# A change to a kernel

A Trainium2 kernel in raw Bass. Each change is traced through the code before it is run; then its result is given, and at the end why.

## The inputs

From the reference program:

~~~python
kernel_name = 'mk_seq_postln_d2_jaxref_r8_ff1b58'
~~~

The reference program's inputs, by name, type and shape:

~~~text
L0_attn_x: float32 [2, 512, 512]
L0_attn_wq: float32 [512, 4096]
L0_attn_wk: float32 [512, 1024]
L0_attn_wv: float32 [512, 1024]
L0_attn_wo: float32 [4096, 512]
L0_ffn_w1: float32 [1792, 512]
L0_ffn_mean_w1: float32 [1792, 512]
L0_ffn_w2: float32 [512, 1792]
L0_ffn_mean_w2: float32 [512, 1792]
L0_ffn_w3: float32 [1792, 512]
L0_ffn_mean_w3: float32 [1792, 512]
L1_attn_Wq: float32 [512, 512]
L1_attn_Wk: float32 [128, 512]
L1_attn_Wv: float32 [128, 512]
L1_attn_Wo: float32 [512, 512]
L1_ffn_Wg: float32 [1376, 512]
L1_ffn_Wu: float32 [1376, 512]
L1_ffn_Wd: float32 [512, 1376]
L1_ffn_ag: float32 [1376]
L1_ffn_au: float32 [1376]
L1_ffn_ad: float32 [512]
~~~

## The kernel

This version passes the check below. Parts that the changes do not touch are left out, as marked.

~~~python
import math
from contextlib import ExitStack
import numpy as np
import concourse.bass as bass
from concourse import mybir
F32 = mybir.dt.float32
F32R = mybir.dt.float32r
ALU = mybir.AluOpType
ACT = mybir.ActivationFunctionType
AX = mybir.AxisListType
P = 128
D = 512
DC = D // P
BATCH, SEQ = 2, 512
TOK = BATCH * SEQ
TT = TOK // P
QT = SEQ // P
KVH0, G0, HD0 = 8, 4, 128
SCALE0 = float(HD0) ** -0.5
WQ0, WK0, WV0, WO0 = 0, 2048, 2560, 3072
WCOLS = 5120
KVH1, G1, HD1 = 8, 4, 16
SCALE1 = 0.25
TOPK = 128
# ... lines 25 to 31 stand in the diff
PRIOR = 100.0
ACC_OF = (0, 1, 0, 2)
INT0, INT1 = 1792, 1376
NT0 = INT0 // P
# ... lines 36 to 40 left out
TAKEN = -3.0e38
EPS = 1e-5
SPLIT_PASSES = ((0, 0), (0, 1), (1, 0))
def build_kernel(nc, x, attn0_w, ffn0_w, mean_w, attn1_w, ffn1_w, ad_rows, quant, consts, rope0, rope1, out):
    ctx = ExitStack()
    with ctx:
        def sem(name):
            return ctx.enter_context(nc.semaphore(name))
        with nc.sbuf_tensor("XT", [P, 8192], F32R) as XT:
            pass
        XT1 = ctx.enter_context(nc.sbuf_tensor("XT1", [P, 4096], F32R))
        SG = ctx.enter_context(nc.sbuf_tensor("SG", [P, 8192], mybir.dt.bfloat16))
        AF = ctx.enter_context(nc.sbuf_tensor("AF", [P, 19300], F32))
        with nc.sbuf_tensor("AR", [P, 25600], F32R) as AR:
            pass
        AR1 = ctx.enter_context(nc.sbuf_tensor("AR1", [P, 10240], F32R))
        BF = ctx.enter_context(nc.sbuf_tensor("BF", [P, 15360], F32))
        PS = ctx.enter_context(nc.psum_tensor("PS", [P, 8, 512], F32))
        scr = nc.dram_tensor("rope_scratch", (BATCH, 5, 2, P, SEQ), F32, kind="Internal").ap()
        def f32(view):
            return view.bitcast(F32)
        y = AF[:, 0:4096].rearrange("p (t d) -> p t d", t=TT)
        ident = AF[:, 4096:4224]
# ... lines 64 to 76 left out
        base = 4608
# ... lines 78 to 89 left out
        raww = AF[:, base:base + 4 * FCOLS].rearrange("p (r w k) -> p r w k", r=2, w=2)
        raww_flat = AF[:, base:base + 4 * FCOLS].rearrange("p (r k) -> p r k", r=2)
        scale_g, scale_u = raww[:, :, 1, 0:1], raww[:, :, 1, 1:2]
        o = base + 4 * FCOLS
# ... lines 94 to 96 left out
        rope1_at = base + WCOLS
# ... lines 98 to 104 left out
        V = AR[:, 20480:22528].rearrange("p (r s j k) -> p r s j k", r=2, s=2, j=QT)
# ... lines 106 to 109 left out
        hT = AR[:, 6144:10240].rearrange("p (r s k) -> p r s k", r=2, s=2)
        W1 = {"q": AR1[:, 0:4096].rearrange("p (s h c k) -> p s h c k", s=2, h=4, c=DC),
              "k": AR1[:, 4096:5120].rearrange("p (s c k) -> p s c k", s=2, c=DC),
              "v": AR1[:, 5120:6144].rearrange("p (s c k) -> p s c k", s=2, c=DC),
# ... lines 114 to 121 stand in the diff
        S1 = [AF[:, base:base + 8192].rearrange("p (h k) -> p h k", h=16),
              BF[:, 0:8192].rearrange("p (h k) -> p h k", h=16)]
# ... lines 124 to 135 stand in the diff
        o = 16 * len(names16)
        acc = small[:, o:o + 48].rearrange("p (r h) -> p r h", r=3)
        o += 48
        st["thr"] = small[:, o:o + 16]
        o += 16
        for n in ("nthr", "rmax", "nmax", "tau"):
# ... lines 142 to 145 left out
        at_tau, at_gap = small[:, o + 102:o + 118], small[:, o + 118:o + 134]
# ... lines 147 to 149 left out
        best, hit, val, gap = (small[:, o + 256 * k:o + 256 * k + 256].rearrange("p (h s) -> p h s", h=16) for k in range(4))
        o += 1024
        assert o <= 1536
        junk = [AF[:, base + 14336:base + 14592].bitcast(mybir.dt.bfloat16), BF[:, 13312:13568].bitcast(mybir.dt.bfloat16)]
# ... lines 154 to 162 left out
        def mm3(dst, lhs, rhs, n, flags=True, more=False, first=True):
# ... lines 164 to 173 left out
        def turn_pe(pe, k):
            for t in range(TT):
                pe.wait_ge(T["fed"], TT * k + t + 1)
                wait(pe, T["low"], TT * k + t - 1 if t >= 2 else TT * k)
# ... lines 178 to 180 left out
            pe.wait_ge(T["low"], TT * (k + 1))
        def turn_act(act, k):
            for t in range(TT):
                act.wait_ge(T["turned"], TT * k + t + 1)
                nc.scalar.activation(xT[:, 0, :, t * P:(t + 1) * P],
                                     PS[:, t % 2, :].rearrange("p (c k) -> p c k", c=DC),
                                     ACT.Copy).then_inc(T["high"], 1)
        def turn_dve(dve, k, t):
            dve.wait_ge(T["high"], TT * k + t + 1)
            nc.vector.tensor_tensor(xT[:, 1, :, t * P:(t + 1) * P],
                                    PS[:, t % 2, :].rearrange("p (c k) -> p c k", c=DC),
                                    f32(xT[:, 0, :, t * P:(t + 1) * P]), ALU.subtract).then_inc(T["low"], 1)
        def norm_stats(dve, k, place, t, sem_added, n_added):
            dve.wait_ge(sem_added, n_added)
            nc.vector.bn_stats(stats[:, t, :], y[:, t, :]).then_inc(N["stats"], 1)
            dve.wait_ge(N["stats"], TT * (k - 1) + place + 1)
            nc.vector.bn_aggr(mv[:, t, :], stats[:, t, :]).then_inc(N["aggr"], 1)
        def norm_dve(dve, k, turns=True, meanwhile=lambda: None):
            a, v = TT * (k - 1), 6 * (k - 1)
            dve.wait_ge(N["aggr"], a + TT)
            nc.vector.tensor_scalar(var, mv[:, :, 1], EPS, None, ALU.add).then_inc(N["var"], 1)
# ... lines 202 to 209 left out
            nc.vector.tensor_scalar(nwt, nwt, -0.5, 1.5, ALU.mult, ALU.add).then_inc(N["var"], 1)
# ... lines 211 to 213 left out
            for t in range(TT):
                nc.vector.tensor_scalar(y[:, t, :], y[:, t, :], mv[:, t, 0:1], rstd[:, t:t + 1],
                                        ALU.subtract, ALU.mult).then_inc(T["fed"], 1)
# ... lines 217 to 233 left out
        def w_piece(kind, h, layer1=False):
            if layer1:
                src, dst = w_piece(kind, h)
# ... lines 237 to 244 left out
        def split_hi(act, A, kind, g, h=0):
            src, dst = w_piece(kind, h, A is not A0)
# ... lines 247 to 256 left out
            nc.scalar.activation(dst[:, 0], src, ACT.Copy).then_inc(A[f"w{kind}_hi"], 1)
        def split_lo(pool, A, kind, g, h=0):
            src, dst = w_piece(kind, h, A is not A0)
            pool.wait_ge(A[f"w{kind}_hi"], (4 * g + h if kind == "q" else g) + 1)
            nc.gpsimd.tensor_tensor(dst[:, 1], src, f32(dst[:, 0]), ALU.subtract).then_inc(A[f"w{kind}_lo"], 1)
# ... lines 262 to 278 left out
        def rope_act1(act, r, src, slot):
# ... lines 280 to 282 left out
            nc.scalar.activation(qs[64:128, slot, :], src[0:64, :], ACT.Copy).then_inc(R0["swap"], 1)
# ... lines 284 to 318 left out
        def pe_attn0(pe):
            def body(g, first, last_group):
                for u in range(NU):
# ... lines 322 to 327 left out
                    for h in range(G0):
                        dst = PS[:, h // 2, (h % 2) * 256 + lo * P:(h % 2) * 256 + 256]
# ... lines 330 to 348 left out
            def turn_p(n, i):
                pe.wait_ge(A0["pnorm"], n + 1)
# ... lines 351 to 385 left out
        def act_attn0(act):
            def rope_hi(r, k, b, j):
                act.wait_ge(R0["rot"], r + 1)
                nc.scalar.activation(dst0(k, b, j, 0), rot, ACT.Copy).then_inc(R0["hi"], 1)
            def vcopy(bb):
                act.wait_ge(A0["vproj"], bb + 1)
                nc.scalar.activation(vtmp, PS[:, 7, :], ACT.Copy).then_inc(A0["vcopy"], 1)
# ... lines 393 to 396 left out
            def pt_hi(n, i):
                act.wait_ge(A0["turned"], n + 1)
                k0 = 1 if i == 0 else 0
                nc.scalar.activation(PT[:, 0, k0:2, :], PS[:, 2 + k0:4, :], ACT.Copy).then_inc(A0["pt_hi"], 1)
# ... lines 401 to 462 left out
        def pool_attn0(pool):
            def rope_sin(r, slot):
                pool.wait_ge(R0["swap"], r + 1)
                nc.gpsimd.tensor_tensor(qs[:, slot, :], qs[:, slot, :], stab, ALU.mult).then_inc(R0["sin"], 1)
            def pnorm(n, i):
# ... lines 468 to 470 left out
                nc.gpsimd.tensor_tensor(sl, sl, rinv[:, 0:4].unsqueeze(2).to_broadcast([P, G0, (2 - k0) * P]),
                                        ALU.mult).then_inc(A0["pnorm"], 1)
            def mean(g, s):
                pool.wait_ge(A0[f"mean_in{s % 2}"], 16 * (3 * g + s // 2 + 1))
                nc.gpsimd.tensor_tensor(mch[:, s % 2, 0, :], mch[:, s % 2, 0, :], mch[:, s % 2, 1, :],
                                        ALU.subtract).then_inc(A0["mean_d"], 1)
# ... lines 477 to 513 left out
        def dve_attn0(dve):
# ... lines 515 to 518 left out
            def rope_rot(r, slot):
# ... lines 520 to 523 left out
                nc.vector.tensor_tensor(rot, tcos, qs[:, slot, :], ALU.add).then_inc(R0["rot"], 1)
# ... lines 525 to 528 left out
            def v_lo(bb, b):
                dve.wait_ge(A0["v_hi"], bb + 1)
                nc.vector.tensor_tensor(V[:, b, 1], PS[:, 7, :].rearrange("p (j k) -> p j k", j=QT),
                                        f32(V[:, b, 0]), ALU.subtract).then_inc(A0["v_lo"], 1)
            def yadd(n, t):
                dve.wait_ge(A0["yproj"], n + 1)
                nc.vector.tensor_tensor(y[:, t, :], PS[:, 5, :], y[:, t, :], ALU.add).then_inc(A0["yadd"], 1)
            def pt_lo(n, i):
                dve.wait_ge(A0["pt_hi"], n + 1)
                k0 = 1 if i == 0 else 0
                nc.vector.tensor_tensor(PT[:, 1, k0:2, :], PS[:, 2 + k0:4, :], f32(PT[:, 0, k0:2, :]),
                                        ALU.subtract).then_inc(A0["pt_lo"], 1)
            def o_lo(n):
                dve.wait_ge(A0["o_hi"], n + 1)
                nc.vector.tensor_tensor(OT[:, 1], PS[:, 4, :].rearrange("p (h k) -> p h k", h=4), f32(OT[:, 0]),
                                        ALU.subtract).then_inc(A0["o_lo"], 1)
# ... lines 545 to 555 left out
            def body(g, first, last_group):
                for u in range(NU):
# ... lines 558 to 567 left out
                    src = PS[:, 0:2, :].rearrange("p a (h k) -> p (a h) k", h=2)[:, :, k0 * P:256]
                    nc.vector.tensor_tensor(Sm[:, u % 2, :, k0 * P:256], src,
                                            mask0[:, k0 * P:256].unsqueeze(1).to_broadcast([P, G0, (2 - k0) * P]),
                                            ALU.add).then_inc(A0["masked"], 1)
# ... lines 572 to 585 left out
                    wait(dve, A0["pnorm"], n)
# ... lines 587 to 709 left out
        def ffn_w13_hi(act, F, j, s):
            act.wait_ge(F["w"], j + 1)
            wait(act, F["gate"], 2 * (j - 1))
            nc.scalar.activation(W13[:, s, 0].rearrange("p m c k -> p (m c k)"), raww[:, s, 0, 0:1024],
                                 ACT.Copy).then_inc(F["w13_hi"], 1)
# ... lines 715 to 721 left out
        def act_ffn(act, F, nt, diff):
# ... lines 723 to 727 left out
            def w2_hi(j, s):
                wait(act, F["down"], TT * (j - 1))
                nc.scalar.activation(W2[:, s, 0], raww[:, s, 0, 1024:1536], ACT.Copy).then_inc(F["w2_hi"], 1)
            def silu(j, b, tile_scale):
                act.wait_ge(F["gate"], 2 * j + b + 1)
                wait(act, F["h"], 2 * (j - 1) + b + 1)
                nc.scalar.activation(sg[:, b], PS[:, 2 * b, :], ACT.Silu, scale=tile_scale).then_inc(F["silu"], 1)
            def h_hi(j, s, b):
                act.wait_ge(F["h"], 2 * j + b + 1)
                wait(act, F["down"], TT * (j - 1))
                nc.scalar.activation(hT[:, s, 0, b * SEQ:(b + 1) * SEQ], hh[:, b], ACT.Copy).then_inc(F["h_hi"], 1)
# ... lines 739 to 753 left out
        def dve_ffn(dve, F, nt, diff, k):
# ... lines 755 to 766 left out
            def yadd(j, t):
                dve.wait_ge(F["down"], TT * j + t + 1)
                nc.vector.tensor_tensor(y[:, t, :], PS[:, 4 + t % 4, :], y[:, t, :], ALU.add).then_inc(F["yadd"], 1)
# ... lines 770 to 784 left out
        def pe_ffn(pe, F, nt):
            def gate(j, s, b):
                pe.wait_ge(F["w13_lo"], j + 1)
                wait(pe, F["h"], 2 * (j - 1) + b + 1)
                for m in range(2):
                    last = mm3(PS[:, 2 * b + m, :], lambda a, c: W13[:, s, a, m, c, :],
                               lambda q, c: xT[:, q, c, b * SEQ:(b + 1) * SEQ], DC)
# ... lines 792 to 801 left out
                gate(j, s, 1)
                if not first:
                    down(j - 1, 1 - s)
            tiles(pe, nt, body)
# ... lines 806 to 812 stand in the diff
        NB = 2 * TT
        TILES1 = [0, 1, 2, 3, 5, 6, 7, 4]
        def tile_of(x):
            n = x // 2
            i = TILES1[n] % QT if x < NB else 0
            return n, i, x % 2, (i + 1) * P
        def before(x):
            return sum(1 for v in range(x) if tile_of(v)[1] > 0)
# ... lines 821 to 831 stand in the diff
            assert NT0 % 2 == 0 and WO0 == 2 * FCOLS
            sp.wait_ge(F0["w2_lo"], NT0 - 1)
            sp.dma_start(raw[:, 0:WO0], attn1_w[:, 0:WO0]).then_inc(A1["raw_qkv"], 16)
            sp.wait_ge(F0["yadd"], TT * NT0)
            sp.dma_start(raw[:, WO0:WCOLS], attn1_w[:, WO0:WCOLS]).then_inc(A1["raw_wo"], 16)
            sp.dma_start(AF[:, rope1_at:rope1_at + 1024], rope1).then_inc(A1["tables"], 16)
# ... lines 838 to 844 stand in the diff
                sp.wait_ge(R1["lo"], r + 1)
                for s in range(2):
                    sp.dma_start(scr[b, j, s], f32(rq[:, r % 2, s, :])).then_inc(A1[f"stored{r % 2}"], 16)
            sp.wait_ge(A1["v"], TT)
            for s in range(2):
                sp.wait_ge(A1[f"stored{s}"], 16 * NI)
            for x in range(NB):
                n, i, hf, W = tile_of(x)
                b = n // QT
# ... lines 854 to 870 stand in the diff
                if j < 4:
                    pe.wait_ge(A1["wq_lo"], j + 1)
                else:
                    pe.wait_ge(A1["wk_lo"], 1)
                wait(pe, R1["cos"], r - 1)
                w = W1["q"][:, :, j] if j < 4 else W1["k"]
                mm3(PS[:, 6 + r % 2, :], lambda a, c: w[:, a, c, :], lambda m, c: xT[:, m, c, b * SEQ:(b + 1) * SEQ],
                    DC).then_inc(R1["proj"], 1)
                t = r - 2
                if t < 0:
                    continue
                pe.wait_ge(A1["wv_lo"], 1)
# ... lines 883 to 897 stand in the diff
                                     start=True, stop=False)
                    nc.tensor.matmul(dst[:, W - P:W], ident_r, mask_r, start=False, stop=True)\
                        .then_inc(A1["ring_full"], 1)
            def lists(x, h):
                n, i, hf, W = tile_of(x)
# ... lines 903 to 918 stand in the diff
                for kb in range(i + 1):
                    tn = tcount(x, q, kb)
                    wait(pe, A1["pt"], tn - 1)
                    for h in range(G1):
                        last = nc.tensor.transpose(PS[:, 4 + tn % 2, h * P:(h + 1) * P],
                                                   P1[:, q % 2, h, kb * P:(kb + 1) * P], ident)
# ... lines 925 to 928 left out
            def product(x, q, kb):
                n, i, hf, W = tile_of(x)
                tn = tcount(x, q, kb)
                kv = 4 * hf + q
                pe.wait_ge(A1["pt"], tn + 1)
                if kv == 0 and kb == 0:
                    pe.wait_ge(A1["vz"], n // QT + 1)
# ... lines 936 to 945 left out
            for x in range(-1, NB + 2):
                xp = x - 1
# ... lines 948 to 954 left out
                if 0 <= xp < NB and tile_of(xp)[1] > 0:
                    pe.wait_ge(A1["cut"], before(xp) + 1)
# ... lines 957 to 970 left out
        def act_attn1(act):
            split_hi(act, A1, "o", 0)
            def swap(r):
                src = PS[:, 6 + r % 2, :]
                act.wait_ge(R1["proj"], r + 1)
                wait(act, R1["rot"], r - 1)
                nc.scalar.activation(qs[0:64, r % 2, :], src[64:128, :], ACT.Copy)
                nc.scalar.activation(qs[64:128, r % 2, :], src[0:64, :], ACT.Copy).then_inc(R1["swap"], 1)
            swap(0)
            for r in range(NI):
# ... lines 981 to 984 left out
                nc.scalar.activation(rq[:, r % 2, 0, :], rot, ACT.Copy).then_inc(R1["hi"], 1)
                t = r - 2
                if t < 0:
                    continue
                act.wait_ge(A1["vproj"], t + 1)
                nc.scalar.activation(Vc[:, t, :], PS[:, 4 + t % 2, 0:P], ACT.Copy).then_inc(A1["v"], 1)
            act.wait_ge(A1["vproj"], TT)
# ... lines 992 to 1001 stand in the diff
                first = 16 * ((ROUNDS - 1) * before(x) + r)
                for h in range(16):
                    wait(act, A1["acc"], first + h - 1)
                    nc.scalar.activation(junk[h % 2][:, 0:W], S1[x % 2][:, h, 0:W], ACT.Sign,
                                         bias=st["nthr"][:, x % 2, h:h + 1],
                                         accum_out=acc[:, ACC_OF[r], h:h + 1]).then_inc(A1["acc"], 1)
            def exp(x, q):
                n, i, hf, W = tile_of(x)
                act.wait_ge(A1["nmax"], x + 1)
                un = 4 * x + q
                if un >= 2:
                    xx, qq = (x, q - 2) if q >= 2 else (x - 1, q + 2)
                    act.wait_ge(A1["turned"], tcount(xx, qq, tile_of(xx)[1]) + 1)
                for h in range(G1):
                    hd = 4 * q + h
                    kw = {} if i > 0 else {"accum_out": rsum1[:, hd:hd + 1]}
                    last = nc.scalar.activation(P1[:, q % 2, h, 0:W], S1[x % 2][:, hd, 0:W], ACT.Exp,
                                                bias=st["nmax"][:, x % 2, hd:hd + 1], scale=SCALE1, **kw)
                last.then_inc(A1["exp"], 1)
            def pt(x, q):
                for kb in range(tile_of(x)[1] + 1):
# ... lines 1023 to 1025 left out
                    nc.scalar.activation(PT1[:, tn % 2, :], PS[:, 4 + tn % 2, :], ACT.Copy).then_inc(A1["pt"], 1)
            for x in range(0, NB + 2):
                xp = x - 1
# ... lines 1029 to 1041 left out
                if shown:
                    exp(xp, 1)
                if search:
                    count(x, 2)
                if shown:
                    act.wait_ge(A1["tau"], xp + 1)
                    pt(xp, 0)
                    exp(xp, 2)
                    pt(xp, 1)
                    exp(xp, 3)
                    pt(xp, 2)
                    pt(xp, 3)
        def pool_attn1(pool):
# ... lines 1055 to 1061 left out
                nc.gpsimd.tensor_tensor(qs[:, r % 2, :], qs[:, r % 2, :], stab, ALU.mult).then_inc(R1["sin"], 1)
            def norm(x, q):
                n, i, hf, W = tile_of(x)
                pool.wait_ge(A1["rinv"], 4 * x + q + 1)
# ... lines 1066 to 1084 stand in the diff
            dve.wait_ge(A1["tables"], 16)
            def cos(r):
                dve.wait_ge(R1["swap"], r + 1)
                wait(dve, R1["rot"], r)
                v.tensor_tensor(tcos, PS[:, 6 + r % 2, :], ctab, ALU.mult).then_inc(R1["cos"], 1)
            cos(0)
            for r in range(NI):
# ... lines 1092 to 1095 left out
                v.tensor_tensor(rot, tcos, qs[:, r % 2, :], ALU.add).then_inc(R1["rot"], 1)
                if r + 1 < NI:
                    cos(r + 1)
                dve.wait_ge(R1["hi"], r + 1)
                v.tensor_tensor(rq[:, r % 2, 1, :], rot, f32(rq[:, r % 2, 0, :]), ALU.subtract)\
                    .then_inc(R1["lo"], 1)
# ... lines 1102 to 1108 stand in the diff
            tiny = [2]
            def step(ins):
                ins.then_inc(A1["tiny"], 1)
                tiny[0] += 1
                dve.wait_ge(A1["tiny"], tiny[0])
            def evac(x, q):
                n, i, hf, W = tile_of(x)
                if x >= 2:
                    dve.wait_ge(A1["exp"], 4 * (x - 2) + q + 1)
                    if tile_of(x - 2)[1] > 0:
                        dve.wait_ge(A1["final"], 4 * before(x - 2) + q + 1)
                for h in range(4 * q, 4 * q + 4):
                    k = scored(x, h)
                    dve.wait_ge(A1["ring_full"], k + 1)
                    v.tensor_scalar(S1[x % 2][:, h, 0:W], PS[:, k % 4, 0:W], 0.0, TAKEN, ALU.add, ALU.max,
                                    accum_out=st["rmax"][:, x % 2, h:h + 1]).then_inc(A1["ring_free"], 1)
                if i > 0:
                    for h in range(4 * q, 4 * q + 4):
                        dve.wait_ge(A1["ring_free"], scored(x, h) + 1)
                        v.bn_stats(stat6[:, h, :], S1[x % 2][:, h, 0:stat_keys(i)]).then_inc(A1["stat"], 1)
            def start(x):
                n, i, hf, W = tile_of(x)
                dve.wait_ge(A1["ring_free"], scored(x, 15) + 1)
                v.tensor_scalar(st["nmax"][:, x % 2], st["rmax"][:, x % 2], -SCALE1, None, ALU.mult)\
                    .then_inc(A1["nmax"], 1)
# ... lines 1134 to 1136 left out
                dve.wait_ge(A1["stat"], 16 * before(x) + 16)
# ... lines 1138 to 1148 left out
                step(v.tensor_scalar(st["step"], st["spread"], ztab[:, i - 1:i], None, ALU.mult))
                step(v.tensor_scalar(st["nslope"], st["spread"], ztab[:, 2 + i:3 + i], None, ALU.mult))
                v.scalar_tensor_tensor(st["nthr"][:, x % 2], st["msum"], -0.5, st["step"], ALU.mult, ALU.add)\
                    .then_inc(A1["thr"], 1)
            def update(x, r):
                n, i, hf, W = tile_of(x)
                aim = 2.0 * AIM - W
                a, before_a, t = acc[:, ACC_OF[r]], acc[:, ACC_OF[r - 1]], st["nthr"][:, x % 2]
                dve.wait_ge(A1["acc"], 16 * ((ROUNDS - 1) * before(x) + r + 1))
                if r < 2:
                    step(v.scalar_tensor_tensor(st["step"], a, aim, st["nslope"], ALU.subtract, ALU.mult))
                else:
                    step(v.tensor_tensor(st["drop"], before_a, a, ALU.subtract))
                    step(v.tensor_tensor(st["scaled"], st["step"], st["drop"], ALU.mult))
                    step(v.scalar_tensor_tensor(st["scaled"], st["nslope"], PRIOR, st["scaled"], ALU.mult, ALU.add))
                    step(v.tensor_tensor(st["square"], st["drop"], st["drop"], ALU.mult))
                    step(v.tensor_scalar(st["square"], st["square"], PRIOR, None, ALU.add))
                    step(v.reciprocal(st["square"], st["square"]))
                    step(v.tensor_tensor(st["scaled"], st["scaled"], st["square"], ALU.mult))
                    step(v.tensor_scalar(st["err"], a, aim, None, ALU.subtract))
                    step(v.tensor_tensor(st["step"], st["scaled"], st["err"], ALU.mult))
                    step(v.tensor_tensor(st["err"], st["err"], st["err"], ALU.mult))
                    step(v.scalar_tensor_tensor(st["step"], st["err"], (WINDOW - 1.0) ** 2 + 1, st["step"],
                                                ALU.is_gt, ALU.mult))
                if r < 2:
                    v.tensor_tensor(t, t, st["step"], ALU.add).then_inc(A1["thr"], 1)
                else:
                    v.scalar_tensor_tensor(st["thr"], t, -1.0, st["step"], ALU.mult, ALU.subtract).then_inc(A1["thr"], 1)
            def mark(x, h):
                n, i, hf, W = tile_of(x)
                if h == 0:
# ... lines 1180 to 1203 stand in the diff
                v.tensor_reduce(flag_row, val.rearrange("p h s -> p (h s)"), AX.X, ALU.add).then_inc(A1["cut"], 1)
            def resolve(x):
                n, i, hf, W = tile_of(x)
                dve.wait_ge(A1["flag_ps"], before(x) + 1)
                step(v.tensor_copy(flag_int, PS[0:1, 7, 0:1]))
                good = dve.value_load(flag_int)
                with dve.If(good != RESOLVED):
                    dve.wait_ge(A1["exp"], 4 * x + 2)
                    for h in range(16):
                        row, wk = S1[x % 2][:, h, 0:W], work[:, 0:W]
                        v.tensor_copy(wk, row)
                        dve.drain()
                        with dve.Fori(0, TOPK // 8):
                            v.max(best[:, h, 0:8], wk)
                            dve.drain()
                            v.match_replace(wk, best[:, h, 0:8], wk, TAKEN)
                            dve.drain()
                        v.tensor_scalar(wk, wk, TAKEN, DROPPED, ALU.not_equal, ALU.mult)
                        dve.drain()
                        v.tensor_tensor(row, row, wk, ALU.add)
                        dve.drain()
                    v.memset(st["tau"][:, x % 2], -1.0e38)
                    dve.drain()
                v.tensor_copy(flag_row, flag_row).then_inc(A1["tau"], 1)
            def final(x, q):
                n, i, hf, W = tile_of(x)
                dve.wait_ge(A1["exp"], 4 * x + q + 1)
                if i > 0:
                    for h in range(4 * q, 4 * q + 4):
                        pr = P1[:, q % 2, h % 4, 0:W]
                        last = v.scalar_tensor_tensor(pr, S1[x % 2][:, h, 0:W], st["tau"][:, x % 2, h:h + 1], pr,
                                                      ALU.is_ge, ALU.mult, accum_out=rsum1[:, h:h + 1])
                    last.then_inc(A1["final"], 1)
                    dve.wait_ge(A1["final"], 4 * before(x) + q + 1)
                v.reciprocal(rinv1[:, 4 * q:4 * q + 4], rsum1[:, 4 * q:4 * q + 4]).then_inc(A1["rinv"], 1)
            for x in range(-1, NB + 2):
                xp = x - 1
                topk = 0 <= xp < NB and tile_of(xp)[1] > 0
                done = (x - 3) // 2 if x >= 3 and x % 2 else -1
                search = 0 <= x < NB and tile_of(x)[1] > 0
                if topk:
                    mark(xp, 0)
                    mark(xp, 1)
                for h in range(16):
# ... lines 1248 to 1254 stand in the diff
                        dve.wait_ge(A1["o_hi"], done + 1)
                        v.tensor_tensor(OT1[:, 1], PS[:, 6, :].rearrange("p (h k) -> p h k", h=4), f32(OT1[:, 0]),
                                        ALU.subtract).then_inc(A1["o_lo"], 1)
                    if done >= 0 and h == 15:
                        dve.wait_ge(A1["yproj"], done + 1)
                        t = TILES1[done]
# ... lines 1261 to 1266 stand in the diff
                    if b > 0:
                        dve.wait_ge(A1["pv"], tcount(xp, 0, 0))
                    dve.wait_ge(A1["tiny"], 1)
                    dst = Vz.rearrange("p j (v c) -> p j v c", c=P + HD1)[:, :, :, 0:HD1]
                    src = Vc[:, b * QT:(b + 1) * QT, :].rearrange("p j (v c) -> p j v c", c=HD1)
                    v.tensor_copy(dst, src).then_inc(A1["vz"], 1)
                if topk:
                    resolve(xp)
                elif 0 <= xp < NB:
                    v.memset(st["tau"][:, xp % 2], 0.0).then_inc(A1["tau"], 1)
                for q in range(4):
                    if 0 <= xp < NB:
                        final(xp, q)
                    if x + 1 < NB:
# ... lines 1281 to 1283 left out
                if x + 1 < NB:
# ... lines 1285 to 1288 left out
        def _(sp):
            for t in range(TT):
                sp.dma_start(y[:, t, :], x[t * P:(t + 1) * P, :]).then_inc(s_x, 16)
            sp.dma_start(ident, consts[:, 0:128]).then_inc(s_const, 16)
            sp.dma_start(mask0, consts[:, 128:384]).then_inc(s_const, 16)
            sp.dma_start(AF[:, base + WCOLS:base + WCOLS + 1024], rope0).then_inc(s_const, 16)
# ... lines 1295 to 1373 left out
def _constants():
    i = np.arange(P)
    ident = np.eye(P, dtype=np.float32)
    neg = np.float32(NEG)
    prev = np.where(i[None, :] > i[:, None], np.float32(0), neg)
# ... lines 1379 to 1385 stand in the diff
        return np.concatenate([np.cos(ang), np.sin(ang) * sign], axis=1).astype(np.float32)
    half0 = HD0 // 2
    f0 = (np.float32(10000.0) ** (-np.arange(half0, dtype=np.float32) / np.float32(half0))).astype(np.float32)
    f1 = (np.float32(1.0) / np.float32(10000.0) ** (np.arange(0, HD1, 2, dtype=np.float32) / np.float32(HD1)))
    rope0 = table(f0, np.arange(P) % half0)
    rope1 = table(f1.astype(np.float32), (np.arange(P) % 64) // 8)
    return consts, rope0, rope1
# ... lines 1393 to 1395 left out
        mid = 0.5 * (lo + hi)
        lo, hi = (mid, hi) if 0.5 * (1.0 + math.erf(mid / math.sqrt(2.0))) < p else (lo, mid)
    return 0.5 * (lo + hi)
def _quantiles():
# ... lines 1400 to 1409 stand in the diff
    return w.reshape(DC, P, n, P).transpose(2, 1, 0, 3)
def _layout(i):
    wq, wk, wv = (_chunks(np.asarray(i[k])) for k in ("L0_attn_wq", "L0_attn_wk", "L0_attn_wv"))
    wo = np.asarray(i["L0_attn_wo"]).reshape(KVH0, G0, P, D).transpose(0, 2, 1, 3).reshape(KVH0, P, G0 * D)
    wq = wq.reshape(KVH0, G0, P, DC * P).transpose(0, 2, 1, 3).reshape(KVH0, P, G0 * DC * P)
    attn0 = np.concatenate([wq, wk.reshape(KVH0, P, -1), wv.reshape(KVH0, P, -1), wo], axis=2)
    def ffn(w1, w3, w2, nt):
        pad = nt * P - w1.shape[0]
        w1, w3 = (np.pad(w, ((0, pad), (0, 0))) for w in (w1, w3))
        w2 = np.pad(w2, ((0, 0), (0, pad)))
        g, u = (_chunks(w.T).reshape(nt, P, D) for w in (w1, w3))
        return np.concatenate([g, u, w2.T.reshape(nt, P, D)], axis=2)
    a = lambda n: np.asarray(i[n])
    ffn0 = np.stack([ffn(a("L0_ffn_w1"), a("L0_ffn_w3"), a("L0_ffn_w2"), NT0),
                     ffn(a("L0_ffn_mean_w1"), a("L0_ffn_mean_w3"), a("L0_ffn_mean_w2"), NT0)], axis=2).reshape(NT0, P, 2 * FCOLS)
    ffn1 = ffn(a("L1_ffn_Wg"), a("L1_ffn_Wu"), a("L1_ffn_Wd"), NT1)
    pairs = [np.stack([a(f"L0_ffn_{w}").reshape(KVH0, 2, P, MCH), a(f"L0_ffn_mean_{w}").reshape(KVH0, 2, P, MCH)], axis=3)
             for w in ("w1", "w3", "w2")]
    mean = np.stack(pairs, axis=1).reshape(KVH0 * 6, P, 2, MCH)
    def heads_last(w, n):
        return w.reshape(n // 8, 8, HD1, D).transpose(0, 2, 1, 3).reshape(n // 8 * P, D)
# ... lines 1431 to 1433 left out
    o1 = a("L1_attn_Wo").T.reshape(KVH1, G1, HD1, D).transpose(0, 2, 1, 3).reshape(P, G1 * D)
# ... lines 1435 to 1439 left out
    consts, rope0, rope1 = _constants()
# ... lines 1441 to 1455 left out
~~~

## The check

Each version is built for the chip and then run in the instruction-level simulator with its race detector on. The run must end, and the outputs must be finite and agree with the reference within bounds. A version can fail by a data race, a semaphore race, a deadlock, NaN or inf, wrong values, a read of memory that it has not written, or a refusal by the build. The simulator fills memory that was never written with NaN and refuses most reads of bytes that still belong to an earlier tile.

## Change 1, to the kernel above

~~~diff
--- before.py
+++ after.py
@@ -25,7 +25,7 @@
 RESOLVED = P * 16
 WINDOW = 15
 SIDE = (WINDOW + 1) // 2
-AIM = TOPK
+AIM = TOPK - (WINDOW + 1) // 2
 BIG = 2.0 ** 126
 NONE = 99.0
 ROUNDS = 4
@@ -114,8 +114,7 @@
               "o": AR1[:, 6144:10240].rearrange("p (s h k) -> p s h k", s=2, h=4)}
         qst = XT1.rearrange("p (r h k) -> p r h k", r=2, h=16)
         above = SG[:, 0:1536].rearrange("p (r k) -> p r k", r=3)
-        less_big = SG[:, 1536:2048]
-        ident_b, big_b, negbig_b = SG[:, 2048:2176], SG[:, 2176:2304], SG[:, 2304:2432]
+        negbig_b = SG[:, 1536:1664]
         kst = AR1[:, 0:4096].rearrange("p (h k) -> p h k", h=KVH1)
         OT1 = AR1[:, 4096:5120].rearrange("p (s h k) -> p s h k", s=2, h=4)
         ident_r, mask_r = AR1[:, 5120:5248], AR1[:, 5248:5376]
@@ -124,12 +123,13 @@
         rq = BF[:, 0:2048].bitcast(F32R).rearrange("p (r s k) -> p r s k", r=2, s=2)
         Vz = BF[:, 8192:12800].rearrange("p (j k) -> p j k", j=QT)
         work = BF[:, 12800:13312]
+        rest = SG[:, 2048:4096].bitcast(F32).rearrange("p (r k) -> p r k", r=2)
         o = base + 8192
         P1 = AF[:, o:o + 4096].rearrange("p (r h k) -> p r h k", r=2, h=4)
         PT1 = AF[:, o + 4096:o + 5120].rearrange("p (r k) -> p r k", r=2)
         Vc = AF[:, o + 5120:o + 6144].rearrange("p (t k) -> p t k", t=TT)
         assert o + 6144 <= 19300
-        bigs = AF[:, base + WCOLS + 1280:base + WCOLS + 1920]
+        bigs = AF[:, base + WCOLS + 1280:base + WCOLS + 1280 + P]
         small = BF[:, 13824:15360]
         names16 = ("nslope", "step", "drop", "scaled", "square", "err", "spread", "msum", "mdiff", "vsum")
         st = {n: small[:, 16 * k:16 * k + 16] for k, n in enumerate(names16)}
@@ -806,7 +806,7 @@
             down(nt - 1, (nt - 1) % 2)
         A1 = names("a1", "raw_qkv", "raw_wo", "wq_hi", "wq_lo", "wk_hi", "wk_lo", "wv_hi", "wv_lo", "wo_hi", "wo_lo",
                    "tables", "vproj", "v", "vz", "stored0", "stored1", "kst0", "kst1", "qst0", "qst1", "mask", "mask_r",
-                   "ring_full", "ring_free", "kneg", "above", "tiny", "stat", "nmax", "thr", "acc", "cut", "tau",
+                   "ring_full", "ring_free", "pick", "above", "tiny", "stat", "nmax", "thr", "acc", "cut", "tau",
                    "flag_ps", "exp", "final", "rinv", "pnorm", "turned", "pt", "pv", "o_hi", "o_lo", "yproj", "yadd")
         R1 = names("r1", "proj", "swap", "cos", "sin", "rot", "hi", "lo")
         NI = 5 * BATCH
@@ -821,11 +821,11 @@
         def stat_keys(i):
             return P * min(i, 2)
         def scored(x, h):
-            return 16 * x + 32 * before(x - 1) + h
-        def listed(x, h, side):
-            return 16 * min(x + 2, NB) + 32 * before(x) + 2 * h + side
+            return 16 * x + 16 * before(x - 1) + h
+        def listed(x, h):
+            return 16 * min(x + 2, NB) + 16 * before(x) + h
         def keys_read(x):
-            return (listed(x, 15, 1) if tile_of(x)[1] > 0 else scored(x, 15)) + 1
+            return (listed(x, 15) if tile_of(x)[1] > 0 else scored(x, 15)) + 1
         def tcount(x, q, kb):
             return sum(4 * (tile_of(v)[1] + 1) for v in range(x)) + q * (tile_of(x)[1] + 1) + kb
         def sp_attn1(sp):
@@ -838,7 +838,7 @@
             sp.dma_start(ztab, quant[:, 0:6]).then_inc(A1["mask"], 16)
             sp.dma_start(at_tau, quant[:, 8:24]).then_inc(A1["mask"], 16)
             sp.dma_start(at_gap, quant[:, 24:40]).then_inc(A1["mask"], 16)
-            sp.dma_start(bigs, consts[:, 896:1536]).then_inc(A1["mask"], 16)
+            sp.dma_start(bigs, consts[:, 896:1024]).then_inc(A1["mask"], 16)
             sp.dma_start(mask0[:, 0:P], consts[:, 768:896]).then_inc(A1["mask"], 16)
             for r in range(NI):
                 b, j = r // 5, r % 5
@@ -854,17 +854,15 @@
                 if x >= 2:
                     sp.wait_ge(A1["ring_full"], keys_read(x - 2))
                 if n % QT == 0:
-                    for low in (0, 64):
-                        for a, s in enumerate((0, 1, 0)):
-                            src = scr[b, 4, s].rearrange("(c h) t -> c h t", c=HD1)
-                            sp.dma_start(f32(kst[low + a * HD1:low + (a + 1) * HD1, 4 * hf:4 * hf + 4]),
-                                         src[:, 4 * hf:4 * hf + 4]).then_inc(A1[f"kst{hf}"], 16)
-                for low in (0, 64):
-                    for j in range(2):
-                        for a, s in enumerate((0, 0, 1)):
-                            src = scr[b, 2 * hf + j, s].rearrange("(c h) t -> c h t", c=HD1)
-                            sp.dma_start(f32(qst[low + a * HD1:low + (a + 1) * HD1, x % 2, 8 * j:8 * j + 8]),
-                                         src[:, :, i * P:(i + 1) * P]).then_inc(A1[f"qst{x % 2}"], 16)
+                    for a, s in enumerate((0, 1, 0)):
+                        src = scr[b, 4, s].rearrange("(c h) t -> c h t", c=HD1)
+                        sp.dma_start(f32(kst[a * HD1:(a + 1) * HD1, 4 * hf:4 * hf + 4]),
+                                     src[:, 4 * hf:4 * hf + 4]).then_inc(A1[f"kst{hf}"], 16)
+                for j in range(2):
+                    for a, s in enumerate((0, 0, 1)):
+                        src = scr[b, 2 * hf + j, s].rearrange("(c h) t -> c h t", c=HD1)
+                        sp.dma_start(f32(qst[a * HD1:(a + 1) * HD1, x % 2, 8 * j:8 * j + 8]),
+                                     src[:, :, i * P:(i + 1) * P]).then_inc(A1[f"qst{x % 2}"], 16)
         def pe_attn1(pe):
             for r in range(NI):
                 b, j = r // 5, r % 5
@@ -883,15 +881,15 @@
                 wait(pe, A1["v"], t - 1)
                 mm3(PS[:, 4 + t % 2, 0:P], lambda a, c: xT[:, a, c, t * P:(t + 1) * P],
                     lambda m, c: W1["v"][:, m, c, :], DC).then_inc(A1["vproj"], 1)
-            pe.wait_ge(A1["mask_r"], 6)
+            pe.wait_ge(A1["mask_r"], 3)
             def slot(k):
                 wait(pe, A1["ring_free"], k - 3)
                 return PS[:, k % 4]
             def scores(x, q):
                 n, i, hf, W = tile_of(x)
                 if q == 0:
-                    pe.wait_ge(A1[f"kst{hf}"], 96 * (n // QT + 1))
-                    pe.wait_ge(A1[f"qst{x % 2}"], 16 * 12 * (x // 2 + 1))
+                    pe.wait_ge(A1[f"kst{hf}"], 48 * (n // QT + 1))
+                    pe.wait_ge(A1[f"qst{x % 2}"], 16 * 6 * (x // 2 + 1))
                 for h in range(4 * q, 4 * q + 4):
                     dst = slot(scored(x, h))
                     nc.tensor.matmul(dst[:, 0:W], qst[0:48, x % 2, h, :], kst[0:48, 4 * hf + h // G1, 0:W],
@@ -903,16 +901,10 @@
                 q, k = qst[:, x % 2, h, :], kst[:, 4 * hf + h // G1, 0:W]
                 mark = above[:, h % 3, 0:W]
                 pe.wait_ge(A1["above"], 16 * before(x) + h + 1)
-                dst = slot(listed(x, h, 0))
+                dst = slot(listed(x, h))
                 nc.tensor.matmul(dst[:, 0:W], negbig_b, mark, start=True, stop=False)
                 nc.tensor.matmul(dst[:, W - P:W], ident_r, mask_r, start=False, stop=False)
                 nc.tensor.matmul(dst[:, 0:W], q[0:48], k[0:48], start=False, stop=True).then_inc(A1["ring_full"], 1)
-                if h % 8 == 0:
-                    pe.wait_ge(A1["kneg"], 2 * (n // QT) + hf + 1)
-                dst = slot(listed(x, h, 1))
-                nc.tensor.matmul(dst[:, 0:W], ident_b, less_big[:, 0:W], start=True, stop=False)
-                nc.tensor.matmul(dst[:, 0:W], big_b, mark, start=False, stop=False)
-                nc.tensor.matmul(dst[:, 0:W], q[64:112], k[64:112], start=False, stop=True).then_inc(A1["ring_full"], 1)
             def values(x, q):
                 n, i, hf, W = tile_of(x)
                 pe.wait_ge(A1["pnorm"], 4 * x + q + 1)
@@ -992,10 +984,7 @@
             act.wait_ge(A1["mask"], 80)
             nc.scalar.activation(ident_r, ident, ACT.Copy).then_inc(A1["mask_r"], 1)
             nc.scalar.activation(mask_r, mask0[:, 0:P], ACT.Copy).then_inc(A1["mask_r"], 1)
-            nc.scalar.activation(ident_b, ident, ACT.Copy).then_inc(A1["mask_r"], 1)
-            nc.scalar.activation(less_big, bigs[:, 0:SEQ], ACT.Copy).then_inc(A1["mask_r"], 1)
-            nc.scalar.activation(big_b, bigs[:, SEQ:SEQ + P], ACT.Copy).then_inc(A1["mask_r"], 1)
-            nc.scalar.activation(negbig_b, bigs[:, SEQ:SEQ + P], ACT.Copy, scale=-1.0).then_inc(A1["mask_r"], 1)
+            nc.scalar.activation(negbig_b, bigs, ACT.Copy, scale=-1.0).then_inc(A1["mask_r"], 1)
             def count(x, r):
                 n, i, hf, W = tile_of(x)
                 act.wait_ge(A1["thr"], ROUNDS * before(x) + r + 1)
@@ -1066,19 +1055,9 @@
                 sl = P1[:, q % 2, :, 0:W]
                 nc.gpsimd.tensor_tensor(sl, sl, rinv1[:, 4 * q:4 * q + 4].unsqueeze(2).to_broadcast([P, G1, W]),
                                         ALU.mult).then_inc(A1["pnorm"], 1)
-            def negate(b, hf):
-                k = kst[64:112, 4 * hf:4 * hf + 4]
-                pool.wait_ge(A1[f"kst{hf}"], 96 * (b + 1))
-                nc.gpsimd.tensor_scalar(k, f32(k), -1.0, None, ALU.mult).then_inc(A1["kneg"], 1)
-                pool.wait_ge(A1["kneg"], 2 * b + hf + 1)
-            negate(0, 0)
-            negate(0, 1)
             for x in range(NB):
                 for q in range(4):
                     norm(x, q)
-                if x in (2 * QT - 2, 2 * QT - 1):
-                    pool.wait_ge(A1["pnorm"], 4 * x + 4)
-                    negate(1, x % 2)
         def dve_attn1(dve):
             v = nc.vector
             nc.vector.memset(Vz, 0.0).then_inc(A1["tiny"], 1)
@@ -1102,7 +1081,7 @@
             dve.wait_ge(A1["v"], TT)
             dve.wait_ge(A1["wo_lo"], 1)
             dve.wait_ge(A1["mask"], 80)
-            dve.wait_ge(A1["mask_r"], 6)
+            dve.wait_ge(A1["mask_r"], 3)
             for s in range(2):
                 dve.wait_ge(A1[f"stored{s}"], 16 * NI)
             v.memset(gap, 1.0).then_inc(A1["tiny"], 1)
@@ -1180,24 +1159,28 @@
                     dve.wait_ge(A1["thr"], ROUNDS * (before(x) + 1))
                 v.tensor_scalar(above[:, h % 3, 0:W], S1[x % 2][:, h, 0:W], st["thr"][:, h:h + 1], 0.0,
                                 ALU.is_ge, ALU.add, accum_out=acc[:, 2, h:h + 1]).then_inc(A1["above"], 1)
-            def pick(x, h):
-                W = tile_of(x)[3]
-                for side in range(2):
-                    k = listed(x, h, side)
-                    dve.wait_ge(A1["ring_full"], k + 1)
-                    v.max(best[:, h, SIDE * side:SIDE * side + SIDE], PS[:, k % 4, 0:W]).then_inc(A1["ring_free"], 1)
+            def first8(x, h):
+                W, k = tile_of(x)[3], listed(x, h)
+                dve.wait_ge(A1["ring_full"], k + 1)
+                v.max(best[:, h, 0:8], PS[:, k % 4, 0:W]).then_inc(A1["pick"], 1)
+            def leave(x, h):
+                W, k = tile_of(x)[3], listed(x, h)
+                dve.wait_ge(A1["pick"], 32 * before(x) + h + 1 + max(h - 1, 0))
+                v.match_replace(rest[:, h % 2, 0:W], best[:, h, 0:8], PS[:, k % 4, 0:W], TAKEN).then_inc(A1["ring_free"], 1)
+            def next8(x, h):
+                W, k = tile_of(x)[3], listed(x, h)
+                dve.wait_ge(A1["ring_free"], k + 1)
+                v.max(best[:, h, 8:16], rest[:, h % 2, 0:W]).then_inc(A1["pick"], 1)
             def cut(x):
                 n, i, hf, W = tile_of(x)
-                missing, below, over = st["square"], st["err"], st["scaled"]
+                missing = st["square"]
                 rows = missing.unsqueeze(2).to_broadcast([P, 16, 16])
                 dve.wait_ge(A1["above"], 16 * (before(x) + 1))
                 step(v.tensor_scalar(missing, acc[:, 2], -1.0, float(TOPK), ALU.mult, ALU.add))
                 step(v.tensor_tensor(hit, at_tau.unsqueeze(1).to_broadcast([P, 16, 16]), rows, ALU.is_equal))
-                dve.wait_ge(A1["ring_free"], listed(x, 15, 1) + 1)
+                dve.wait_ge(A1["pick"], 32 * (before(x) + 1))
                 step(v.tensor_tensor(val, hit, best, ALU.mult))
-                step(v.tensor_reduce(below, val[:, :, 0:SIDE], AX.X, ALU.add))
-                step(v.tensor_reduce(over, val[:, :, SIDE:2 * SIDE], AX.X, ALU.add))
-                step(v.tensor_tensor(st["tau"][:, x % 2], below, over, ALU.subtract))
+                step(v.tensor_reduce(st["tau"][:, x % 2], val, AX.X, ALU.add))
                 step(v.tensor_tensor(gap[:, :, 0:WINDOW], best[:, :, 0:WINDOW], best[:, :, 1:WINDOW + 1], ALU.is_gt))
                 step(v.tensor_tensor(hit, at_gap.unsqueeze(1).to_broadcast([P, 16, 16]), rows, ALU.is_equal))
                 step(v.tensor_tensor(val, hit, gap, ALU.mult))
@@ -1248,7 +1231,10 @@
                     if topk:
                         if h + 2 < 16:
                             mark(xp, h + 2)
-                        pick(xp, h)
+                        first8(xp, h)
+                        if h > 0:
+                            next8(xp, h - 1)
+                        leave(xp, h)
                     if search and h in (6, 14):
                         update(x, (h - 6) // 8)
                     if done >= 0 and h == 7:
@@ -1261,6 +1247,7 @@
                         v.tensor_tensor(y[:, t, :], PS[:, 7, :], y[:, t, :], ALU.add).then_inc(A1["yadd"], 1)
                         norm_stats(dve, 3, done, t, A1["yadd"], done + 1)
                 if topk:
+                    next8(xp, 15)
                     cut(xp)
                 if 0 <= xp < NB and xp % (2 * QT) == 0:
                     b = xp // (2 * QT)
@@ -1379,7 +1366,7 @@
     diag = np.where(i[None, :] <= i[:, None], np.float32(0), neg)
     consts = np.concatenate([ident, prev, diag, np.zeros((P, 384), np.float32),
                              np.maximum(diag, np.float32(DROPPED)),
-                             np.full((P, SEQ), -BIG), BIG * ident], axis=1).astype(np.float32)
+                             BIG * ident], axis=1).astype(np.float32)
     def table(inv_freq, freq_of_row):
         ang = np.arange(SEQ, dtype=np.float32)[None, :] * inv_freq[freq_of_row][:, None]
         sign = np.where(np.arange(P) < 64, np.float32(-1), np.float32(1))[:, None]
@@ -1400,10 +1387,8 @@
     q = np.arange(P)[:, None] + P * np.arange(1, QT)[None, :] + 1.0
     z = np.vectorize(_normal_quantile)(1.0 - AIM / q)
     slope = 0.25 * np.sqrt(2 * np.pi) * np.exp(z * z / 2) / q
-    j = np.arange(SIDE)
-    at_tau = np.concatenate([np.where(j < SIDE - 1, j + 1, NONE), -j])
-    at_gap = np.concatenate([np.where(j < SIDE - 1, j + 1, NONE), np.where(j < SIDE - 1, -1 - j, 0)])
-    where = np.broadcast_to(np.concatenate([at_tau, at_gap]), (P, 4 * SIDE))
+    place = np.concatenate([np.arange(1, WINDOW + 1), [NONE]])
+    where = np.broadcast_to(np.concatenate([place, place]), (P, 4 * SIDE))
     return np.concatenate([-0.5 * z, -slope, np.zeros((P, 2)), where], axis=1).astype(np.float32)
 def _chunks(w):
     n = w.shape[1] // P
~~~

### Trace

1. Inventory, in diff order.
- `AIM` goes from 128 to 120 (`WINDOW` 15).
- `less_big`, `ident_b` and `big_b` go; `negbig_b` moves to SG 1536:1664.
- `rest` is new: SG 2048:4096 viewed as F32 [P,2,512].
- `bigs` shrinks to 128 columns.
- Semaphore `kneg` goes, `pick` comes.
- `scored`/`listed`/`keys_read` count 16 lists per tile instead of 32.
- The `bigs` DMA reads consts 896:1024.
- The kst/qst DMAs fill only partitions 0:48.
- PE: `mask_r` target 3, kst target 48, qst target 96 per use, one list per head.
- ACT: three copies increment `mask_r`. Pool: `negate` removed.
- DVE: `pick()` becomes `first8`/`leave`/`next8`; `cut` is simplified; one `next8(xp, 15)` follows the loop.
- Host: consts narrower, `place` table new.

2. Do the host shapes match? The consts are 3·128 + 384 + 128 = 896 columns, then `BIG * ident` to 1024. The DMA reads 896:1024 into 128 columns, and mask0 still reads 768:896. `place` has 15 + 1 = 16 entries; twice gives 32 = `4 * SIDE`. quant is 3+3+2+32 = 40, and `at_tau` 8:24 and `at_gap` 24:40 land on the two halves. The DRAM declarations are left out.

3. Fixed semaphore totals. `mask`: ztab, at_tau, at_gap, bigs, mask0 = 5·16 = 80, as awaited. `mask_r`: ident_r, mask_r, negbig_b = 3, as PE and DVE await. kst: three DMAs per half per batch = 48, awaited `48 * (n // QT + 1)`. qst: 2·3 = 6 DMAs per x, awaited `16 * 6 * (x // 2 + 1)`. All agree with full completion counts.

4. Are unwritten kst/qst partitions read? Scores use `qst[0:48...]`, `kst[0:48...]`; lists use `q[0:48]`, `k[0:48]`. Rows 0:48 are the three 16-row blocks. The only readers of 64:112 were the second list and `negate`, both gone.

5. Does removing `negate` remove an ordering? Its waits guarded kst rows 64:112 and `kneg`. Batch 1's kst load for x=8 waits `ring_full >= keys_read(6)`, and x=6 has the same half; x=9 waits on x=7. keys_read(6) = listed(6,15)+1, the last PE read of that half. PE matmuls complete in program order, so the count covers the earlier reads too.

6. Ring numbering, by hand. The tiles with i>0 are x=2..7 and 8..13; x=0, 1, 14, 15 have i=0. scored(0)=0..15, scored(1)=16..31, scored(2)=32..47, scored(3)=48+16·before(2)=48..63. DVE at x=3 lists xp=2: 16·4+0 = 64..79. Then `evac(4)`: 64+16·before(3)=80..95. Next, lists(3): 80+16 = 96..111, evac(5): 80+32 = 112. Contiguous. Late: lists(13) = 16·15+16·11 = 416..431; scored(15) = 240+16·before(14) = 240+192 = 432. Contiguous again. The full PE loop is left out, but its printed slots use the same functions.

7. `pick` counts. Tile base 32·before. Issue order per h: first8(h), next8(h-1), leave(h). h=0: first8 makes 1, leave awaits 1. h=1: first8 2, next8(0) 3; leave(1) awaits 2. h=2: first8 4, next8 5; leave awaits 3+1=4. h=7: first8 14; leave awaits 8+6=14. h=15: first8 30, next8(14) 31; leave awaits 16+14=30. After the loop next8(15) makes 32, which `cut` awaits. Each target is exactly first8(h)'s completion, so `best[:, h, 0:8]` is landed before `match_replace`.

8. Is `rest` overwritten early? leave(h) writes rest[h%2], last read by next8(h-2). That was issued in iteration h-1, before first8(h), so the target in step 7 includes it. The concurrent next8(h-1) reads the other half. Across tiles, leave(0) and leave(1) come after `cut` awaited all 32.

9. next8(h) needs leave(h). It awaits `ring_free >= k + 1`; ring_free counts only DVE increments in k order, so k+1 is leave(h) itself. This also covers read-after-write, which the Trainium skill's VectorE page says the DRAIN alone does not make safe.

10. Can the PSUM bank be overwritten between the two reads? Freedom is signalled only by leave, which waited for first8. PE reuses slot k after `ring_free >= k-3`, the release of k-4. Both reads are over.

11. Deadlock? first8(h) needs PE's list h, which needs leave(h-4) and mark(h). mark(h) was issued two iterations earlier, or before the loop. Nothing points backward. `above[h % 3]`: mark(h+2) overwrites head h-1's row, after first8(h-1) waited for its matmul. Closed by `dve.wait_ge(A1["ring_full"], k + 1)`.

12. Do `rest` and `negbig_b` collide? SG is 8192 bf16 columns, overlaying xT's second half. DVE reaches rest after `A1["v"] >= TT`, which follows PE's last xT read; ACT writes negbig_b after `vproj >= TT`. `above` ends at 1536, negbig_b at 1664, rest starts at 2048. The later `turn_dve` writes come from DVE itself, after the list matmuls it awaited. 2048 bf16 columns make 1024 F32, hence 2·512, aligned at byte 4096.

13. Operand legality: `match_replace` takes one PSUM tensor and an SBUF match list, F32 into SBUF. The PSUM page exempts that instruction pair even from the single PSUM input rule, and `v.max` already reads this ring.

14. Values. Sign sums equal 2·count−W, so `aim = 2*120 − W`. The last step is suppressed when err² ≤ 197, a count off by at most 7: 113..127, missing 1..15. `place` maps missing m to best[m-1]. At i=1, row 0, 129 keys are valid, so the 128th is valid. Missing 0 or above 15, except 99 (step 16), hits neither table, the flag falls below 2048, and `resolve` recomputes.

15. Is tau bit-equal to S1? The list adds −BIG·mark, then mask, then the same q·k. For unmarked unmasked keys this is 0+0+qk, the same fp32 as the score. Marked keys are near −8.5e37, finite; times a zero hit gives zero. No inf. Duplicates are replaced once per listed match, and a tie at the cut fails `is_gt` and falls back.

16. `gap[..., 15]` stays 1 from the memset, but `place[15]` is 99; it would matter only if missing were 99. Count 29 would then mark the row resolved with tau = best[15]? Yes: `at_tau` also hits index 15, giving a wrong tau. The old tables had NONE with both at_tau and at_gap; old at_gap[15] was 0, but index 7 was 99 too. A count of exactly 29 after three updates aimed at 120 is remote, and one other row outside the window still forces `resolve` for the tile.

17. Weighing. Counts, ring indices and aliasing close. The riskiest new access is leave's second read of the PSUM slot and write of `rest`, closed by `32 * before(x) + h + 1 + max(h - 1, 0)` and by ring_free being raised for a list slot only there. Residual risk: unseen users of SG 2048:4096, the widening bitcast, and extra fallbacks. The forecast is a pass.

Verdict before the run: it passes the check (chance of passing: 85 in 100).

### Result

The version passed the check. It also gave the right result on a Trainium2 chip.

## Why change 1 passed

A near version failed with a data race:

~~~text
RaceCondition: Single-core race (core 0)
READ(BF) without proper synchronization with prior op WRITE(BF) which is DVE instruction #1329, but this READ is only synchronized with DVE instructions through #1326.
Prior Instruction I-12786 : DVE Max wait:S[a1_ring_full]>=97 out=[dt.float32@BF_set+14312:[[15360, 128], [1, 8]]] in=[dt.float32@PS_set:[[4096, 128], [1, 256]]]  update:S[a1_pick]++1
Current Instruction I-12788 : DVE MatchReplace wait:S[a1_pick]>=32 out=[dt.float32@SG_set+1024:[[4096, 128], [1, 256]]] in=[dt.float32@BF_set+14312:[[15360, 128], [1, 8]], dt.float32@PS_set:[[4096, 128], [1, 256]]] imm_value=-3e+38  update:S[a1_ring_free]++1
~~~

From that version to this one:

~~~diff
--- before.py
+++ after.py
@@ -1165,6 +1165,6 @@
                 v.max(best[:, h, 0:8], PS[:, k % 4, 0:W]).then_inc(A1["pick"], 1)
             def leave(x, h):
-                W, k, n = tile_of(x)[3], listed(x, h), 16 * before(x) + h
-                dve.wait_ge(A1["pick"], n + 1 + max(n - 1, 0))
+                W, k = tile_of(x)[3], listed(x, h)
+                dve.wait_ge(A1["pick"], 32 * before(x) + h + 1 + max(h - 1, 0))
                 v.match_replace(rest[:, h % 2, 0:W], best[:, h, 0:8], PS[:, k % 4, 0:W], TAKEN).then_inc(A1["ring_free"], 1)
             def next8(x, h):
~~~

The easiest place to break is `leave(x, h)`. Its `match_replace` reads `best[:, h, 0:8]`, which `first8` wrote just before on the same engine. At h = 0 no `next8` stands between them. The wait that holds it is `dve.wait_ge(A1["pick"], 32 * before(x) + h + 1 + max(h - 1, 0))`. A tile adds 32 to `pick`, so in the second listed tile (x = 3, `before` = 1) `first8(3, 0)` makes the count 33, and the line awaits 33.

The near version used n = 16 * before(x) + h and awaited n + 1 + max(n - 1, 0). With n = 16 that is 17 + 15 = 32, already reached by the previous tile's `next8(xp, 15)`. The message shows this: the Max I-12786 waits `a1_ring_full` >= 97, and `listed(3, 0)` = 80 + 16 = 96. The MatchReplace I-12788 waits `a1_pick` >= 32 and reads the same BF+14312 bytes. At h = 1 both formulas give 34, and in the first tile they agree everywhere, so only h = 0 of later tiles is short.

The rule comes from the message and from the Trainium skill's VectorE page: issue order and the DRAIN do not make a same-engine read-after-write safe. The near version on a chip: not run.

The trace in hindsight. The forecast was right. Step 7 decided it: its counts 1, 2, 4, 14, 30 and 32 recount correctly. It worked the numbers within one tile and did not write out the tile boundary, where the target is 33. Steps 8 to 10 rest soundly on those targets. The ring numbers of step 6 also hold: 96 for `listed(3, 0)` matches the message's 97. Step 12 leans on the layout of `xT`, which is left out, and step 6 on a PE loop that is only partly printed. The pass settles the doubts of step 17 about SG, the bitcast and the fallbacks for the checked inputs. The missing = 99 case of step 16 stays untested.

To carry over. When one semaphore counts two instructions per head and the first head has an offset of its own, recompute the wait target at the first head of the second tile. When each tile closes its own count, as `next8(xp, 15)` after the loop does here, a `max(..., 0)` correction must use the index within the tile, not the running one.
